# A change to a kernel

A Trainium2 kernel in raw Bass for eight cores. Each change is traced through the code before it is run; then its result is given, and at the end why.

## The inputs

From the reference program:

~~~python
kernel_name = 'mk_metaformer_d1_conv_nhwc512_r4_8652d1'
~~~

The reference program's inputs, by name, type and shape, before any split over the cores:

~~~text
x: float32 [32, 56, 56, 128]
L0_conv_w1: float32 [1, 1, 128, 64]
L0_conv_g1: float32 [64]
L0_conv_b1: float32 [64]
L0_conv_m1: float32 [64]
L0_conv_v1: float32 [64]
L0_conv_w2: float32 [3, 3, 2, 64]
L0_conv_g2: float32 [64]
L0_conv_b2: float32 [64]
L0_conv_m2: float32 [64]
L0_conv_v2: float32 [64]
L0_conv_w3: float32 [1, 1, 64, 128]
L0_conv_g3: float32 [128]
L0_conv_b3: float32 [128]
L0_conv_m3: float32 [128]
L0_conv_v3: float32 [128]
L0_ffn_Wa: float32 [3, 40, 40]
L0_ffn_ba: float32 [3, 40]
L0_ffn_Ws: float32 [3, 40, 40]
L0_ffn_bs: float32 [3, 40]
~~~

## The kernel

This version passes the check below. Parts that the changes do not touch are left out, as marked.

~~~python
from contextlib import ExitStack
import numpy as np
import concourse.bass as bass
from concourse import mybir
F32 = mybir.dt.float32
BF16 = mybir.dt.bfloat16
ALU = mybir.AluOpType
ACT = mybir.ActivationFunctionType
AX_X = mybir.AxisListType.X
P = 128
CORES = 8
BATCH_ALL, HEIGHT, WIDTH, C = 32, 56, 56, 128
BATCH = BATCH_ALL // CORES
CM = 64
HALF = CM // 2
PAIRS = BATCH // 2
NJ, NQ = 7, 8
NPAIR = (NJ + 1) // 2
NK, NO = 4, 2
RING = HEIGHT // (NK * NO)
GROUPS = PAIRS * RING
NT = NJ * P
NH = NT // NO
WPAD = 2
WROW = NJ * NQ * 2
WSLOT = WPAD + WROW
WLEN = RING * NK * WSLOT + 2 * WPAD
WIN_ROWS = (1, 2, 0, 3)
GE = 40
UNITS = 3
U0 = GE + 1
U1 = GE + 2
FW = 32
FB = UNITS * FW
NB = 3
NOUT = 6
YROWS = 32
YSTEP = 11
NIBBLE = 16
BN_EPS = 0.001
LN1_EPS, LN2_EPS = 1e-6, 1e-5
ROUND = float(2 ** 23)
BIG = float(2 ** 100)
F_NIB, F_HI, F_MID, F_LO, F_ONE, F_OFF = 0, 9, 15, 19, 21, 24
BEHIND = 5
ACT_TILES, ACT_FIRST, FIRST = 3, 2, 5
BASE_TILES, LAST_TILES, LAST = 1, 5, 4
LAST_FREE = 3
WARM = 6
KEEP_WARM = 5
STEPS = GROUPS + 12
FILLED, DRAINS = 6, 14
N_VAR = 1
N_LN = N_VAR + 4
N_RS = 3
N_FEAT = 17
F_READ = 5
N_POST = 10
K_ID, K_W16, K_IOTA, K_EPS, K_NHALF, K_PART = 0, 128, 176, 192, 206, 207
K_END = K_PART + 3
E_BN = K_END
E_W1 = E_BN + 4 * 4
EARLY = E_W1 + CM
# ... lines 64 to 68 left out
LATE = L_L2 + (2 * NB - 1) * YROWS
def build(nc, x, early, late, out):
    ctx = ExitStack()
    with ctx:
        def sb(name, shape, dt=F32):
            return ctx.enter_context(nc.sbuf_tensor(name, shape, dt))
        def sem(name):
            return ctx.enter_context(nc.semaphore(name))
# ... lines 77 to 84 left out
        l1_sb = late_sb[0:UNITS * U0, L_L1:L_L2].rearrange("p (s n) -> p s n", s=2)
        l2_sb = late_sb[0:UNITS * U1, L_L2:LATE].rearrange("p (b n) -> p b n", n=YROWS)
        warm = sb("warm", [P, 1])
        bn_scale = sb("bn_scale", [P, 4])
# ... lines 89 to 107 left out
        o_sb = sb("o_sb", [P, RING, NJ, C])
        feat = sb("feat", [P, RING, NB * FB], BF16)
        picks = sb("picks", [P, RING, NJ, 2])
        stats = sb("stats", [P, RING, 2, 2 * NPAIR, 3])
# ... lines 112 to 127 left out
        notadd = sb("notadd", [P, NJ])
        ft_sb = sb("ft_sb", [FB, 2, NB * P], BF16)
        h0_sb = sb("h0_sb", [UNITS * U0, 3, 4 * P])
        h1_sb = sb("h1_sb", [UNITS * U1, 5 * P])
        yt_sb = sb("yt_sb", [NB * YROWS, P])
        both = sb("both", [P, NJ, 3, 2])
        ysel = sb("ysel", [P, NJ, 3])
        yclip = sb("yclip", [P, NJ, 3])
        active = sb("active", [P, NJ])
        yround = sb("yround", [P, NJ, 2])
        target = sb("target", [P, NJ, 2])
        hot = sb("hot", [P, NJ, 2, NIBBLE])
        pt = ctx.enter_context(nc.psum_tensor("pt", [P, 1024], F32))
        p3 = ctx.enter_context(nc.psum_tensor("p3", [P, 1024], F32))
        p1 = ctx.enter_context(nc.psum_tensor("p1", [P, 512], F32))
        p2 = ctx.enter_context(nc.psum_tensor("p2", [P, 512], F32))
        ph0 = ctx.enter_context(nc.psum_tensor("ph0", [P, 512], F32))
        pm = ctx.enter_context(nc.psum_tensor("pm", [P, 512], F32))
        ph1 = pm
        pyt = p1[0:NB * YROWS, 0:P]
        py = pt[:, NT:NT + NB * YROWS]
        early_loaded = sem("early_loaded")
        late_loaded = sem("late_loaded")
        warm_ready = sem("warm_ready")
        x_loaded = [sem(f"x_loaded{v}") for v in range(RING)]
        rows_copied = [sem(f"rows_copied{v}") for v in range(RING)]
        out_stored = [sem(f"out_stored{v}") for v in range(RING)]
        bn_folded = sem("bn_folded")
        bn3_psum = sem("bn3_psum")
        setup_steps = sem("setup_steps")
        rings_cleared = sem("rings_cleared")
        stats1_taken = sem("stats1_taken")
        stats2_taken = sem("stats2_taken")
        ln_steps = sem("ln_steps")
        std_ready = sem("std_ready")
# ... lines 163 to 166 left out
        c1_psum = sem("c1_psum")
        win_ready = sem("win_ready")
        c2_psum = sem("c2_psum")
        h2_ready = sem("h2_ready")
        c3_psum = sem("c3_psum")
        x1_steps = sem("x1_steps")
        feat_steps = sem("feat_steps")
        ft_psum = sem("ft_psum")
# ... lines 175 to 178 left out
        h1_ready = sem("h1_ready")
        yt_psum = sem("yt_psum")
        yt_ready = sem("yt_ready")
        y_psum = sem("y_psum")
        base_ready = sem("base_ready")
# ... lines 184 to 187 left out
        CONV3_SETUP = BN3_DIAG + 1 + 2 * NO
        N_SETUP = CONV3_SETUP + 9 + UNITS + 2
        N_BN = 5
        N_CLEARED = 7
        BN_SCALE1, BN_SCALE2, BN_SCALE3 = 0, 2, 3
        def at(g, count, stage, *part):
            if 0 <= g < count:
                stage(g, *part)
        def base_tiles(g):
            return LAST_TILES if g >= GROUPS - LAST else BASE_TILES
        def act_tiles(g):
            return ACT_FIRST if 1 <= g < FIRST else ACT_TILES
        def feature_rows(g):
            return (p2 if g >= GROUPS - LAST_FREE else ph0)[0:FB, 0:NB * P // 2].bitcast(BF16)
        def layer0_bank(g, c):
            return p3[:, 512:1024] if c == 1 and g >= GROUPS - LAST_FREE else ph0
        with nc.Block() as block:
            @block.sync
            def _(sp):
                def load(g):
                    pair, v = divmod(g, RING)
                    if g >= RING:
                        sp.wait_ge(x1_steps, 2 * (g - RING + 1))
                    if g == 2:
                        sp.dma_start(late_sb[:], late).then_inc(late_loaded, 16)
                    sp.dma_start(x_sb[:, v].rearrange("p j c -> p (j c)"), x[g]).then_inc(x_loaded[v], 16)
                def copy_rows(g):
                    pair, v = divmod(g, RING)
                    sp.wait_ge(win_ready, 2 * g + 2)
                    k = NK * v
                    n = NK - 1 if v == RING - 1 else NK
                    sp.dma_start(win[CM:CM + HALF, :, WSLOT * (k + 1):WSLOT * (k + 1 + n)],
                                 win[HALF:CM, :, WSLOT * k:WSLOT * (k + n)]).then_inc(rows_copied[v], 16)
                    n = 1 if v == 0 else 0
                    sp.dma_start(win[CM + HALF:P, :, WSLOT * (k - 1 + n):WSLOT * (k + NK - 1)],
                                 win[0:HALF, :, WSLOT * (k + n):WSLOT * (k + NK)]).then_inc(rows_copied[v], 16)
                def store(g):
                    pair, v = divmod(g, RING)
                    sp.wait_ge(post_steps, N_POST * (g + 1))
                    sp.dma_start(out[g], o_sb[:, v].rearrange("p j c -> p (j c)")).then_inc(out_stored[v], 16)
                for step in range(STEPS):
                    if step < FILLED:
                        at(step, GROUPS, load)
                        at(step - 4, GROUPS, copy_rows)
                    elif step < DRAINS:
                        at(step, GROUPS, load)
                        at(step - 4, GROUPS, copy_rows)
                        at(step - 11, GROUPS, store)
                    else:
                        at(step - 4, GROUPS, copy_rows)
                        at(step - 11, GROUPS, store)
                for v in range(RING):
                    sp.wait_ge(out_stored[v], 16 * PAIRS)
            @block.tensor
            def _(pe):
                def warm_up(_):
                    for n in range(WARM):
                        nc.tensor.matmul(pm[:].rearrange("p (n c) -> p n c", c=P), ones[:], ones[:, None, :].to_broadcast([P, 4, P]),
                                         start=True, stop=True)
                def keep_warm(_):
                    nc.tensor.matmul(pm[:, 0:2 * P].rearrange("p (n c) -> p n c", c=P), ones[:], ones[:, None, :].to_broadcast([P, 2, P]),
                                     start=True, stop=True)
# ... lines 250 to 252 left out
                def spread_conv3(_):
                    pe.wait_ge(setup_steps, BN3_DIAG)
                    nc.tensor.matmul(p3[:, 0:2 * C], ones[:], diag[:], start=True, stop=True).then_inc(bn3_psum, 1)
                def transpose(g):
                    v = g % RING
                    pe.wait_ge(z_ready, g + 1)
                    pe.wait_ge(z_act_ready, g + 1)
                    if g >= 1:
                        pe.wait_ge(zt_ready, g)
                    shown = g - 8
                    if shown >= 0:
                        pe.wait_ge(post_steps, N_POST * shown + 1)
                    for j in range(NJ):
                        last = nc.tensor.transpose(pt[:, P * j:P * j + P], z_sb[:, v, j], ident)
                    last.then_inc(zt_psum, 1)
                def conv1(g):
                    v = g % RING
                    pe.wait_ge(zt_ready, g + 1)
                    if g >= 1:
                        pe.wait_ge(win_ready, 2 * g)
                    shown = min(g - 7, GROUPS - 1)
                    if shown >= 0:
                        pe.wait_ge(yt_ready, shown + 1)
                    for h in range(2):
                        for o in range(NO):
                            b = NO * h + o
                            last = nc.tensor.matmul(p1[32 * b:32 * b + 32, 0:NH].rearrange("p (j a) -> p j a", j=NJ),
                                                    w1_sb[:, HALF * h:HALF * h + HALF], zt_sb[:, v, :, 64 * o:64 * o + 64],
                                                    start=True, stop=True)
                    last.then_inc(c1_psum, 1)
                def conv2(g, dx):
                    pair, v = divmod(g, RING)
                    if dx == 0:
                        if g == 0:
                            pe.wait_ge(late_loaded, 16)
                        pe.wait_ge(win_ready, 2 * g + 2)
                        if v == 0:
                            pe.wait_ge(rows_copied[v], 32 * (pair + 1))
# ... lines 291 to 296 left out
                        rows = win[:, h, first:first + NK * WSLOT].rearrange("p (k a) -> p k a", a=WSLOT)[:, :, 0:WROW]
                        for o in range(NO):
                            b = NO * o + h
                            last = nc.tensor.matmul(p2[32 * b:32 * b + 32, 0:NH].rearrange("p (k a) -> p k a", k=NK),
                                                    v2_sb[:, h, dx + 1, HALF * o:HALF * o + HALF], rows,
                                                    start=(dx == 0), stop=(dx == -1))
                    if dx == -1:
                        last.then_inc(c2_psum, 1)
                def conv3(g):
                    v = g % RING
                    pe.wait_ge(h2_ready, 2 * (g + 1))
                    if g == 0:
                        pe.wait_ge(setup_steps, CONV3_SETUP)
                    if g >= 1:
                        pe.wait_ge(x1_steps, 2 * g - 1)
                    for j in range(NJ):
                        for o in range(NO):
                            last = nc.tensor.matmul(p3[CM * o:CM * o + CM, P * j:P * j + P], h2_sb[:, j, o], w3_sb[:, o],
                                                    start=True, stop=True)
                    last.then_inc(c3_psum, 1)
                def features(g):
                    v = g % RING
                    pe.wait_ge(feat_steps, N_FEAT * (g + 1))
                    if g == 0:
                        pe.wait_ge(setup_steps, N_SETUP)
                    if g >= GROUPS - LAST_FREE:
                        pe.wait_ge(h2_ready, 2 * GROUPS)
                        pe.wait_ge(ft_ready, g)
                    elif g >= 1:
                        pe.wait_ge(h0_ready, 3 * g)
                    for b in range(NB):
                        last = nc.tensor.transpose(feature_rows(g)[:, P * b:P * b + P], feat[:, v, FB * b:FB * b + FB], ident_bf[:])
                    last.then_inc(ft_psum, 1)
                def cols(c):
                    return (0, 2 * P) if c < 2 else (2 * P, P)
                def layer0(g, c):
                    v = g % RING
                    if c == 0:
                        pe.wait_ge(ft_ready, g + 1)
                    if c > 0 and g >= GROUPS - LAST_FREE:
                        if c == 1:
                            pe.wait_ge(x1_steps, 2 * GROUPS - 1)
                        else:
                            pe.wait_ge(h0_ready, 3 * g + 1)
                    elif c > 0 or g >= 1:
                        pe.wait_ge(h0_ready, 3 * g + c)
                    lo, n = cols(c)
                    for p in range(2):
                        last = nc.tensor.matmul(layer0_bank(g, c)[0:UNITS * U0, n * p:n * p + n], l0_sb[:, c, p], ft_sb[:, g % 2, lo:lo + n],
                                                start=True, stop=True)
                    last.then_inc(h0_psum, 1)
                def layer1(g, c):
                    if c == 0 and g >= 1:
                        pe.wait_ge(h1_ready, 2 * g)
                    if c == 2:
                        pe.wait_ge(h1_ready, 2 * g + 1)
                    pe.wait_ge(h0_ready, 3 * g + c + 1)
                    lo, n = cols(c)
                    first = 2 * P if c == 1 else 0
                    for p in range(2):
                        last = nc.tensor.matmul(ph1[0:UNITS * U1, first:first + n], l1_sb[:, p], h0_sb[:, c, n * p:n * p + n],
                                                start=(p == 0), stop=(p == 1))
                    last.then_inc(h1_psum, 1)
                def layer2(g):
                    v = g % RING
                    pe.wait_ge(h1_ready, 2 * g + 2)
                    if g >= 1:
                        pe.wait_ge(yt_ready, g)
                    newest = min(g + 6, GROUPS - 1)
                    if newest >= 0:
                        pe.wait_ge(win_ready, 2 * (newest + 1))
                    for c, b in ((0, 0), (0, 1), (2, 2), (1, 0), (1, 1)):
                        w = l2_sb[:, 2 * b + (c if b < 2 else 0)]
                        last = nc.tensor.matmul(pyt[YROWS * b:YROWS * (b + 1)], w, h1_sb[:, 2 * P * c + P * (b % 2):2 * P * c + P * (b % 2) + P],
                                                start=(c != 1), stop=(c != 0), skip_group_check=True)
                    last.then_inc(yt_psum, 1)
                def outputs(g):
                    v = g % RING
                    pe.wait_ge(yt_ready, g + 1)
                    if g >= 1:
                        pe.wait_ge(post_steps, N_POST * (g - 1) + 1)
                    t = min(g + 7, GROUPS - 1)
                    if t >= 0:
                        pe.wait_ge(zt_ready, t + 1)
                    nc.tensor.transpose(py, yt_sb[:], ident[0:NB * YROWS, 0:NB * YROWS]).then_inc(y_psum, 1)
                for step in range(STEPS):
                    if step < FILLED:
                        at(step - 2, GROUPS, transpose)
                        at(step - 5, GROUPS, conv2, 0)
                        at(step - 5, GROUPS, conv2, 1)
                        at(step - 3, 1, spread_conv3)
                        at(step - 5, GROUPS, conv2, -1)
                        at(step - 2, KEEP_WARM, keep_warm)
                        at(step - 2, GROUPS, conv1)
                        at(step - 5, GROUPS, conv3)
                    elif step < DRAINS:
                        at(step - 5, GROUPS, conv2, 0)
                        at(step - 8, GROUPS, features)
                        at(step - 9, GROUPS, layer1, 2)
                        at(step - 10, GROUPS, outputs)
                        at(step - 5, GROUPS, conv2, 1)
                        at(step - 8, GROUPS, layer0, 0)
                        at(step - 5, GROUPS, conv2, -1)
                        at(step - 2, GROUPS, transpose)
                        at(step - 8, GROUPS, layer1, 0)
                        at(step - 8, GROUPS, layer0, 1)
                        at(step - 9, GROUPS, layer2)
                        at(step - 2, KEEP_WARM, keep_warm)
                        at(step - 5, GROUPS, conv3)
                        at(step - 2, GROUPS, conv1)
                        at(step - 8, GROUPS, layer0, 2)
                        at(step - 8, GROUPS, layer1, 1)
                    else:
                        at(step - 8, GROUPS, features)
                        at(step - 5, GROUPS, conv2, 0)
                        at(step - 10, GROUPS, outputs)
                        at(step - 9, GROUPS, layer1, 2)
                        at(step - 8, GROUPS, layer0, 0)
                        at(step - 5, GROUPS, conv2, 1)
                        at(step - 2, GROUPS, transpose)
                        at(step - 5, GROUPS, conv2, -1)
                        at(step - 8, GROUPS, layer0, 1)
                        at(step - 9, GROUPS, layer2)
                        at(step - 8, GROUPS, layer1, 0)
                        at(step - 5, GROUPS, conv3)
                        at(step - 2, GROUPS, conv1)
                        at(step - 8, GROUPS, layer0, 2)
                        at(step - 8, GROUPS, layer1, 1)
            @block.scalar
            def _(act):
                act.dma_start(early_sb[:], early).then_inc(early_loaded, 16)
                act.wait_ge(warm_ready, 1)
                nc.scalar.activation(warm[:], warm[:], ACT.Sqrt)
                def zt_out(g):
                    v = g % RING
                    act.wait_ge(zt_psum, g + 1)
                    if g >= RING:
                        act.wait_ge(c1_psum, g - RING + 1)
                    nc.scalar.copy(zt_sb[:, v].rearrange("p j t -> p (j t)"), pt[:, 0:NT]).then_inc(zt_ready, 1)
                def win_out(g, h):
                    v = g % RING
                    if h == 0:
# ... lines 439 to 445 left out
                    dst = win[0:CM, h, WSLOT * NK * v:WSLOT * NK * (v + 1)].rearrange("p (k a) -> p k a", a=WSLOT)[:, :, WPAD:]
                    nc.scalar.activation(dst, p1[block, 0:NH].rearrange("p (a k) -> p k a", k=NK), ACT.Relu,
                                         scale=bn_scale[block, BN_SCALE1 + h:BN_SCALE1 + h + 1],
                                         bias=bn_bias[block, BN_SCALE1 + h:BN_SCALE1 + h + 1]).then_inc(win_ready, 1)
                def h2_out(g):
                    v = g % RING
                    act.wait_ge(c2_psum, g + 1)
                    if g >= 1:
                        act.wait_ge(c3_psum, g)
                    for o in range(NO):
                        rows = slice(CM * o, CM * o + CM)
                        nc.scalar.activation(h2_sb[rows, :, o].rearrange("p j (a k) -> p j a k", k=NK),
                                             p2[rows, 0:NH].rearrange("p (k j a) -> p j a k", k=NK, j=NJ), ACT.Relu,
                                             scale=bn_scale[rows, BN_SCALE2:BN_SCALE2 + 1],
                                             bias=bn_bias[rows, BN_SCALE2:BN_SCALE2 + 1]).then_inc(h2_ready, 1)
                def normalise_act(g, part):
                    v = g % RING
                    if part == 0:
                        act.wait_ge(rs_steps, N_RS * (g + 1))
                        if g >= RING:
                            act.wait_ge(x1_steps, 2 * (g - RING + 1))
                    for j in range(1) if part == 0 else range(1, act_tiles(g)):
                        last = nc.scalar.activation(z_sb[:, v, j], x_sb[:, v, j], ACT.Identity,
                                                    scale=rs_sb[:, v, 0, j:j + 1], bias=rs_sb[:, v, 1, j:j + 1])
                    if part == 1:
                        last.then_inc(z_act_ready, 1)
                def base_act(g, part):
                    v = g % RING
                    w = (v + BEHIND) % RING
                    if part == 0:
                        act.wait_ge(rs_steps, N_RS * (g + BEHIND + 1))
                        act.wait_ge(feat_steps, N_FEAT * g + F_READ)
                    half = (base_tiles(g) + 1) // 2
                    for j in range(half) if part == 0 else range(half, base_tiles(g)):
                        nc.scalar.activation(o_sb[:, v, j], o_sb[:, v, j], ACT.Identity,
                                             scale=rs_sb[:, w, 2, NJ + j:NJ + j + 1],
                                             bias=rs_sb[:, w, 1, NJ + j:NJ + j + 1]).then_inc(base_act_ready, 1)
                def ft_out(g):
                    v = g % RING
                    act.wait_ge(ft_psum, g + 1)
                    if g >= 2:
                        act.wait_ge(h0_psum, 3 * (g - 1))
                    nc.scalar.copy(ft_sb[:, g % 2], feature_rows(g)).then_inc(ft_ready, 1)
                def h0_out(g, c):
                    v = g % RING
                    n = 4 * P if c < 2 else 2 * P
                    act.wait_ge(h0_psum, 3 * g + c + 1)
                    if g >= 1:
                        act.wait_ge(h1_psum, 3 * (g - 1) + c + 1)
                    nc.scalar.activation(h0_sb[:, c, 0:n], layer0_bank(g, c)[0:UNITS * U0, 0:n], ACT.Relu).then_inc(h0_ready, 1)
                def h1_out(g, part):
                    lo, n = ((0, 4 * P), (4 * P, P))[part]
                    act.wait_ge(h1_psum, 3 * g + 2 + part)
                    if g >= 1:
                        act.wait_ge(yt_psum, g)
                    nc.scalar.activation(h1_sb[:, lo:lo + n], ph1[0:UNITS * U1, 0:n], ACT.Relu).then_inc(h1_ready, 1)
                def yt_out(g):
                    v = g % RING
                    act.wait_ge(yt_psum, g + 1)
                    if g >= 1:
                        act.wait_ge(y_psum, g)
                    nc.scalar.copy(yt_sb[:], pyt).then_inc(yt_ready, 1)
                def roots(n):
                    w = n % RING
                    act.wait_ge(ln_steps, N_LN * n + N_VAR)
                    nc.scalar.activation(std[:], veps[:, w], ACT.Sqrt).then_inc(std_ready, 1)
                for step in range(STEPS):
                    if step < FILLED:
                        at(step - 2, GROUPS, normalise_act, 0)
                        at(step - 2, GROUPS, normalise_act, 1)
                        at(step - 1, GROUPS + BEHIND, roots)
                        at(step - 3, GROUPS, win_out, 0)
                        at(step - 3, GROUPS, win_out, 1)
                        at(step - 2, GROUPS, zt_out)
                        at(step - 5, GROUPS, h2_out)
                    elif step < DRAINS:
                        at(step - 2, GROUPS, normalise_act, 0)
                        at(step - 9, GROUPS, h1_out, 0)
                        at(step - 2, GROUPS, normalise_act, 1)
                        at(step - 8, GROUPS, ft_out)
                        at(step - 3, GROUPS, win_out, 0)
                        at(step - 9, GROUPS, h1_out, 1)
                        at(step - 3, GROUPS, win_out, 1)
                        at(step - 8, GROUPS, h0_out, 0)
                        at(step - 5, GROUPS, h2_out)
                        at(step - 8, GROUPS, base_act, 0)
                        at(step - 8, GROUPS, base_act, 1)
                        at(step - 2, GROUPS, zt_out)
                        at(step - 1, GROUPS + BEHIND, roots)
                        at(step - 9, GROUPS, yt_out)
                        at(step - 8, GROUPS, h0_out, 1)
                        at(step - 8, GROUPS, h0_out, 2)
                    else:
                        at(step - 3, GROUPS, win_out, 0)
                        at(step - 8, GROUPS, base_act, 0)
                        at(step - 8, GROUPS, base_act, 1)
                        at(step - 9, GROUPS, h1_out, 0)
                        at(step - 8, GROUPS, ft_out)
                        at(step - 2, GROUPS, normalise_act, 0)
                        at(step - 2, GROUPS, normalise_act, 1)
                        at(step - 9, GROUPS, h1_out, 1)
                        at(step - 8, GROUPS, h0_out, 0)
                        at(step - 3, GROUPS, win_out, 1)
                        at(step - 5, GROUPS, h2_out)
                        at(step - 2, GROUPS, zt_out)
                        at(step - 1, GROUPS + BEHIND, roots)
                        at(step - 8, GROUPS, h0_out, 1)
                        at(step - 9, GROUPS, yt_out)
                        at(step - 8, GROUPS, h0_out, 2)
            @block.gpsimd
            def _(pool):
                nc.gpsimd.memset(ones[:], 1.0).then_inc(rings_cleared, 1)
                pads = win[:, :, WSLOT:-WSLOT - 2 * WPAD].rearrange("p h (k a) -> p h k a", a=WSLOT)[:, :, :, 0:WPAD]
                nc.gpsimd.memset(pads, 0.0).then_inc(rings_cleared, 1)
                nc.gpsimd.memset(win[:, :, 0:WSLOT], 0.0).then_inc(rings_cleared, 1)
                nc.gpsimd.memset(win[:, :, -WSLOT - 2 * WPAD:], 0.0).then_inc(rings_cleared, 1)
                nc.gpsimd.memset(feat[:], 0.0).then_inc(rings_cleared, 1)
                nc.gpsimd.memset(h2_sb[:], 0.0).then_inc(rings_cleared, 1)
                nc.gpsimd.memset(l0_sb[:], 0.0).then_inc(rings_cleared, 1)
                pool.wait_ge(early_loaded, 16)
                gain, shift, mean, var = (bn_sb[:, n] for n in range(4))
                nc.gpsimd.tensor_scalar(bn_tmp[:], var, 1.0, BN_EPS, ALU.mult, ALU.add).then_inc(bn_folded, 1)
                pool.wait_ge(bn_folded, 1)
                nc.gpsimd.tensor_tensor(bn_bias[:], bn_tmp[:], neg_half.to_broadcast([P, 4]), ALU.pow).then_inc(bn_folded, 1)
# ... lines 570 to 575 left out
                def scales(n):
                    w = n % RING
                    pool.wait_ge(ln_steps, N_LN * (n + 1))
                    nc.gpsimd.tensor_scalar(rs_sb[:, w, 3].rearrange("p (n j) -> p n j", n=2), stats[:, w, :, 0:NJ, 1], -1.0, 1.0,
                                            ALU.mult, ALU.mult).then_inc(rs_steps, 1)
                    nc.gpsimd.tensor_scalar(rs_sb[:, w, 2], rs_sb[:, w, 0], 1.0, 1.0, ALU.mult, ALU.add).then_inc(rs_steps, 1)
                    pool.wait_ge(rs_steps, N_RS * n + 1)
                    nc.gpsimd.tensor_tensor(rs_sb[:, w, 1], rs_sb[:, w, 0], rs_sb[:, w, 3], ALU.mult).then_inc(rs_steps, 1)
                def base_pool(g, part):
# ... lines 585 to 590 left out
                    half = (first + NJ) // 2
                    for j in range(first, half) if part == 0 else range(half, NJ):
                        last = nc.gpsimd.tensor_scalar(o_sb[:, v, j], o_sb[:, v, j], rs_sb[:, w, 2, NJ + j:NJ + j + 1],
                                                       rs_sb[:, w, 1, NJ + j:NJ + j + 1], ALU.mult, ALU.add)
                    if part == 1:
                        last.then_inc(base_ready, 1)
                def normalise(g):
                    v = g % RING
                    pool.wait_ge(rs_steps, N_RS * (g + 1))
                    if g >= RING:
                        pool.wait_ge(x1_steps, 2 * (g - RING + 1))
                    pool.nop(nofuse=True)
                    for j in range(act_tiles(g), NJ):
                        last = nc.gpsimd.tensor_scalar(z_sb[:, v, j], x_sb[:, v, j], rs_sb[:, v, 0, j:j + 1],
                                                       rs_sb[:, v, 1, j:j + 1], ALU.mult, ALU.add)
                    last.then_inc(z_ready, 1)
                for step in range(STEPS):
                    if step < FILLED:
                        at(step, GROUPS + BEHIND, scales)
                        at(step, GROUPS, normalise)
                    elif step < DRAINS:
                        at(step - 8, GROUPS, base_pool, 1)
                        at(step, GROUPS + BEHIND, scales)
                        at(step, GROUPS, normalise)
                        at(step - 7, GROUPS, base_pool, 0)
                    else:
                        at(step - 8, GROUPS, base_pool, 1)
                        at(step, GROUPS + BEHIND, scales)
                        at(step - 7, GROUPS, base_pool, 0)
            @block.vector
            def _(dve):
# ... lines 622 to 624 left out
                def fold_conv3(_):
                    dve.wait_ge(bn_folded, N_BN)
                    nc.vector.tensor_scalar(diag[:, 0:C], ident, bn_scale[:, BN_SCALE3:BN_SCALE3 + 1], None, ALU.mult).then_inc(setup_steps, 1)
                    nc.vector.tensor_scalar(diag[:, C:2 * C], ident, bn_bias[:, BN_SCALE3:BN_SCALE3 + 1], None, ALU.mult).then_inc(setup_steps, 1)
                def split_conv3(_):
                    k = BN3_DIAG
                    dve.wait_ge(late_loaded, 16)
                    dve.wait_ge(rings_cleared, N_CLEARED)
                    dve.wait_ge(bn3_psum, 1)
                    nc.vector.tensor_tensor(w3_sb[:], w3_raw[:, None, :].to_broadcast([P, NO, C]),
                                            p3[:, None, 0:C].to_broadcast([P, NO, C]), ALU.mult).then_inc(setup_steps, 1)
                    dve.wait_ge(setup_steps, k + 1)
                    for o in range(NO):
                        row = CM * (1 - o)
                        nc.vector.tensor_copy(w3_sb[row:row + 1, o], p3[row:row + 1, C:2 * C]).then_inc(setup_steps, 1)
                        nc.vector.memset(h2_sb[row:row + 1, :, o], 1.0).then_inc(setup_steps, 1)
                def split_layer0(_):
# ... lines 642 to 670 left out
                def pair_of(tiles, i):
                    if 2 * i + 1 < NJ:
                        return tiles[:, 2 * i:2 * i + 2].rearrange("p t c -> p c t")
                    return tiles[:, 2 * i, :, None].to_broadcast([P, C, 2])
                def stats1(g, i):
                    pair, v = divmod(g, RING)
                    if i == 0:
                        dve.wait_ge(x_loaded[v], 16 * (pair + 1))
                    last = nc.vector.bn_stats(stats[:, v, 0, 2 * i:2 * i + 2].rearrange("p t s -> p (t s)"), pair_of(x_sb[:, v], i))
                    if i == NPAIR - 1:
                        last.then_inc(stats1_taken, 1)
                def stats2(g, i):
                    v = g % RING
                    if i == 0:
                        dve.wait_ge(x1_steps, 2 * (g + 1))
                    last = nc.vector.bn_stats(stats[:, (v + BEHIND) % RING, 1, 2 * i:2 * i + 2].rearrange("p t s -> p (t s)"),
                                              pair_of(o_sb[:, v], i))
                    if i == NPAIR - 1:
                        last.then_inc(stats2_taken, 1)
                def moments(n):
                    w = n % RING
                    if n == 0:
                        dve.wait_ge(early_loaded, 16)
                    dve.wait_ge(stats1_taken, min(n, GROUPS - 1) + 1)
                    if n >= BEHIND:
                        dve.wait_ge(stats2_taken, n - BEHIND + 1)
                    if n >= RING:
                        dve.wait_ge(z_ready, n - RING + 1)
                        dve.wait_ge(z_act_ready, n - RING + 1)
                    nc.vector.scalar_tensor_tensor(veps[:, w].rearrange("p (n j) -> p n j", n=2), stats[:, w, :, 0:NJ, 2], 1.0 / C,
                                                   eps.rearrange("p (n j) -> p n j", n=2), ALU.mult, ALU.add).then_inc(ln_steps, 1)
                def inverse(n, part):
                    w = n % RING
                    k = N_LN * n + N_VAR
                    if part == 0:
                        dve.wait_ge(std_ready, n + 1)
                        nc.vector.reciprocal(inv[:], std[:]).then_inc(ln_steps, 1)
                    elif part == 1:
                        dve.wait_ge(ln_steps, k + 1)
                        nc.vector.scalar_tensor_tensor(half_sq[:], inv[:], -0.5, inv[:], ALU.mult, ALU.mult).then_inc(ln_steps, 1)
                    elif part == 2:
                        dve.wait_ge(ln_steps, k + 2)
                        nc.vector.tensor_tensor(near_one[:], half_sq[:], veps[:, w], ALU.mult).then_inc(ln_steps, 1)
                    else:
                        dve.wait_ge(ln_steps, k + 3)
                        old = n - RING - BEHIND
# ... lines 717 to 720 left out
                def residual(g, part):
                    pair, v = divmod(g, RING)
                    z = z_sb[:, v].rearrange("p j c -> p (j c)")
                    if part == 0:
                        dve.wait_ge(c3_psum, g + 1)
                        nc.vector.tensor_tensor(z, p3[:, 0:NT], z, ALU.add).then_inc(x1_steps, 1)
                    else:
                        dve.wait_ge(x1_steps, 2 * g + 1)
                        if g >= RING:
                            dve.wait_ge(out_stored[v], 16 * pair)
                        nc.vector.scalar_tensor_tensor(o_sb[:, v].rearrange("p j c -> p (j c)"), z, 0.0, x_sb[:, v].rearrange("p j c -> p (j c)"),
                                                       ALU.max, ALU.add).then_inc(x1_steps, 1)
                def features(g, part):
                    v = g % RING
# ... lines 735 to 738 left out
                    def spread(ap, n):
                        return ap[:, :, :, None].to_broadcast([P, NJ, ap.shape[2], n])
                    def each(ap, n):
                        return ap[:, :, None].to_broadcast([P, NJ, n])
                    if part == 0:
                        dve.wait_ge(ln_steps, N_LN * (g + BEHIND + 1))
                        nc.vector.tensor_tensor(tvar[:], veps[:, w, NJ:], rs_sb[:, w, 0, NJ:], ALU.mult).then_inc(feat_steps, 1)
                        dve.wait_ge(rs_steps, N_RS * (g + BEHIND + 1))
                        nc.vector.tensor_tensor(cen[:], o_sb[:, v, :, 45:47], each(rs_sb[:, w, 3, NJ:], 2), ALU.add).then_inc(feat_steps, 1)
                    elif part == 1:
                        dve.wait_ge(feat_steps, k + 1)
                        nc.vector.scalar_tensor_tensor(thr[:], tvar[:], 0.5, stats[:, w, 1, 0:NJ, 1], ALU.mult, ALU.add).then_inc(feat_steps, 1)
                        dve.wait_ge(feat_steps, k + 2)
                        nc.vector.tensor_tensor(yv[:], cen[:], each(rs_sb[:, w, 0, NJ:], 2), ALU.mult).then_inc(feat_steps, 1)
                    elif part == 2:
                        dve.wait_ge(feat_steps, k + 3)
                        nc.vector.scalar_tensor_tensor(flags[:], o_sb[:, v, :, 0:64], 1.0, each(thr[:], 64),
# ... lines 756 to 759 left out
                        nc.vector.tensor_copy(f[:, :, F_HI:F_MID].rearrange("p t (a n) -> p t a n", n=3), spread(yv[:], 3)).then_inc(feat_steps, 1)
                    elif part == 3:
                        if g == 0:
                            dve.wait_ge(setup_steps, N_SETUP)
# ... lines 764 to 770 left out
                        nc.vector.tensor_tensor(m[:, :, 0], flags[:, :, 0], flags[:, :, 1], ALU.mult).then_inc(feat_steps, 1)
                    elif part == 4:
                        dve.wait_ge(feat_steps, k + 7)
                        nc.vector.tensor_reduce(best[:], hits[:].rearrange("p t (a n) -> p t a n", n=NIBBLE), AX_X, ALU.min).then_inc(feat_steps, 1)
                        dve.wait_ge(feat_steps, k + 8)
                        nc.vector.tensor_copy(f[:, :, F_MID:F_LO].rearrange("p t (a n) -> p t a n", n=2), spread(rest[:], 2)).then_inc(feat_steps, 1)
                        dve.wait_ge(feat_steps, k + 9)
                        nc.vector.tensor_tensor(notadd[:], flags[:, :, 0], m[:, :, 0], ALU.subtract).then_inc(feat_steps, 1)
                    elif part == 5:
                        dve.wait_ge(feat_steps, k + 10)
                        nc.vector.tensor_scalar(some[:], best[:], 0.0, None, ALU.is_lt).then_inc(feat_steps, 1)
# ... lines 782 to 784 left out
                        nc.vector.tensor_tensor(m[:, :, 1], notadd[:], flags[:, :, 2], ALU.mult).then_inc(feat_steps, 1)
                    else:
                        dve.wait_ge(feat_steps, k + 13)
                        nc.vector.scalar_tensor_tensor(f[:, :, F_NIB:F_HI].rearrange("p t (a n) -> p t a n", n=3), spread(best[:], 3), float(NIBBLE),
# ... lines 789 to 791 left out
                def post(g, part):
# ... lines 793 to 795 left out
                    if part == 0:
# ... lines 797 to 799 left out
                        nc.vector.tensor_tensor(active[:], m[:, :, 0], m[:, :, 1], ALU.add).then_inc(post_steps, 1)
                    elif part == 1:
                        dve.wait_ge(post_steps, k + 1)
                        nc.vector.tensor_tensor(ysel[:], both[:, :, :, 0], both[:, :, :, 1], ALU.add).then_inc(post_steps, 1)
                    elif part == 2:
                        dve.wait_ge(post_steps, k + 3)
                        nc.vector.tensor_scalar(yclip[:], ysel[:], 0.0, float(NIBBLE - 1), ALU.max, ALU.min).then_inc(post_steps, 1)
                    elif part == 3:
                        dve.wait_ge(post_steps, k + 4)
                        nc.vector.tensor_scalar(yround[:], yclip[:, :, 0:2], ROUND, ROUND, ALU.add, ALU.subtract).then_inc(post_steps, 1)
                    elif part == 4:
                        dve.wait_ge(post_steps, k + 5)
                        nc.vector.scalar_tensor_tensor(target[:], yround[:], 1.0, active[:, :, None].to_broadcast([P, NJ, 2]),
                                                             ALU.add, ALU.mult).then_inc(post_steps, 1)
                    elif part == 5:
                        dve.wait_ge(post_steps, k + 6)
                        nc.vector.tensor_tensor(hot[:], iota1[:, None, None, :].to_broadcast([P, NJ, 2, NIBBLE]),
# ... lines 817 to 909 left out
def _constants():
    k = np.zeros((P, K_END), np.float32)
    k[:, K_ID:K_ID + P] = np.eye(P)
    k[:, K_W16:K_W16 + 48] = np.tile(np.arange(-16, 0), 3)
    k[:, K_IOTA:K_IOTA + 16] = np.arange(1, 17)
    k[:, K_EPS:K_EPS + NJ] = LN1_EPS
    k[:, K_EPS + NJ:K_EPS + 2 * NJ] = LN2_EPS
    k[:, K_NHALF] = -0.5
    for row, part in _feature_parts():
        for t in range(UNITS):
            k[FW * t + row, K_PART + part] = 1.0
    return k
def _feature_parts():
    rows = [(F_NIB + 3 * a + n, n) for a in range(3) for n in range(3)]
    rows += [(F_HI + 3 * a + n, n) for a in range(2) for n in range(3)]
    rows += [(F_MID + 2 * a + n, n) for a in range(2) for n in range(2)]
    rows += [(F_LO + a, 0) for a in range(2)]
    rows += [(F_ONE + n, n) for n in range(3)]
    rows += [(F_OFF + a, 0) for a in range(2)]
    return rows
# ... lines 930 to 947 left out
def _place(inputs):
# ... lines 949 to 951 left out
    for n, part in enumerate("gbmv"):
        p1, p2, p3 = f[part + "1"], f[part + "2"], f[part + "3"]
        bn[:, n, 0] = np.tile(p1[:HALF], 4)
        bn[:, n, 1] = np.tile(p1[HALF:], 4)
        bn[:, n, 2] = np.tile(p2, 2)
# ... lines 957 to 965 left out
    l0 = np.tile(_layer0(W, bias).transpose(2, 0, 1, 3), (UNITS, 1, 1, 1))
# ... lines 967 to 973 left out
        def head(t, m, row, which):
            l2[t, :GE, m, row] = W[p][2][which]
            l2[t, GE + p, m, row] = bias[p][2][which]
# ... lines 977 to 992 left out
    w3 = np.tile(f["w3"].reshape(CM, C), (NO, 1))
# ... lines 994 to 996 left out
IMAGE_DIMS = (PAIRS, 2, RING, NK, NO, NJ, NQ, C)
GROUP_ORDER = (0, 2, 4, 6, 1, 3, 5, 7)
def _to_groups(images):
    return np.ascontiguousarray(images.reshape(IMAGE_DIMS).transpose(GROUP_ORDER)).reshape(GROUPS, P, NT)
def _from_groups(groups):
    dims = [IMAGE_DIMS[d] for d in GROUP_ORDER]
    return groups.reshape(dims).transpose(np.argsort(GROUP_ORDER)).reshape(BATCH, HEIGHT, WIDTH, C)
def kernel(**inputs):
    import concourse.bacc as bacc
    from concourse.bass_utils import run_bass_kernel_spmd as run
    nc = bacc.Bacc("TRN2", target_bir_lowering=False, num_devices=CORES)
    weights = {f"{n}_dram": a for n, a in _place({n: a for n, a in inputs.items() if n != "x"}).items()}
    x = np.asarray(inputs["x"]).reshape(CORES, BATCH, HEIGHT, WIDTH, C)
    per_core = [{"x_dram": _to_groups(x[core]), **weights} for core in range(CORES)]
    args = [nc.dram_tensor(n, a.shape, mybir.dt.from_np(a.dtype), kind="ExternalInput").ap() for n, a in per_core[0].items()]
    args.append(nc.dram_tensor("out_dram", (GROUPS, P, NT), F32, kind="ExternalOutput").ap())
    build(nc, *args)
    results = run(nc, per_core, core_ids=list(range(CORES))).results
    return np.concatenate([_from_groups(r["out_dram"]) for r in results], axis=0)
~~~

## The check

Each version is built for the chip and then run in the instruction-level simulator with its race detector on. The run must end, and the outputs must be finite and agree with the reference within bounds. A version can fail by a data race, a semaphore race, a deadlock, NaN or inf, wrong values, a read of memory that it has not written, or a refusal by the build. The simulator fills memory that was never written with NaN and refuses most reads of bytes that still belong to an earlier tile.

## Change 1, to the kernel above

~~~diff
--- before.py
+++ after.py
@@ -144,7 +144,7 @@
         ph0 = ctx.enter_context(nc.psum_tensor("ph0", [P, 512], F32))
         pm = ctx.enter_context(nc.psum_tensor("pm", [P, 512], F32))
         ph1 = pm
-        pyt = p1[0:NB * YROWS, 0:P]
+        pyt = p3[0:NB * YROWS, NT:NT + P]
         py = pt[:, NT:NT + NB * YROWS]
         early_loaded = sem("early_loaded")
         late_loaded = sem("late_loaded")
@@ -200,7 +200,7 @@
         def feature_rows(g):
             return (p2 if g >= GROUPS - LAST_FREE else ph0)[0:FB, 0:NB * P // 2].bitcast(BF16)
         def layer0_bank(g, c):
-            return p3[:, 512:1024] if c == 1 and g >= GROUPS - LAST_FREE else ph0
+            return p1[:] if c == 1 and g >= GROUPS - LAST_FREE else ph0
         with nc.Block() as block:
             @block.sync
             def _(sp):
@@ -270,9 +270,6 @@
                     pe.wait_ge(zt_ready, g + 1)
                     if g >= 1:
                         pe.wait_ge(win_ready, 2 * g)
-                    shown = min(g - 7, GROUPS - 1)
-                    if shown >= 0:
-                        pe.wait_ge(yt_ready, shown + 1)
                     for h in range(2):
                         for o in range(NO):
                             b = NO * h + o
@@ -309,6 +306,9 @@
                         pe.wait_ge(setup_steps, CONV3_SETUP)
                     if g >= 1:
                         pe.wait_ge(x1_steps, 2 * g - 1)
+                    shown = g - 4
+                    if shown >= 0:
+                        pe.wait_ge(yt_ready, shown + 1)
                     for j in range(NJ):
                         for o in range(NO):
                             last = nc.tensor.matmul(p3[CM * o:CM * o + CM, P * j:P * j + P], h2_sb[:, j, o], w3_sb[:, o],
@@ -335,7 +335,7 @@
                         pe.wait_ge(ft_ready, g + 1)
                     if c > 0 and g >= GROUPS - LAST_FREE:
                         if c == 1:
-                            pe.wait_ge(x1_steps, 2 * GROUPS - 1)
+                            pe.wait_ge(win_ready, 2 * GROUPS)
                         else:
                             pe.wait_ge(h0_ready, 3 * g + 1)
                     elif c > 0 or g >= 1:
@@ -362,9 +362,8 @@
                     pe.wait_ge(h1_ready, 2 * g + 2)
                     if g >= 1:
                         pe.wait_ge(yt_ready, g)
-                    newest = min(g + 6, GROUPS - 1)
-                    if newest >= 0:
-                        pe.wait_ge(win_ready, 2 * (newest + 1))
+                    newest = min(g + 3, GROUPS - 1)
+                    pe.wait_ge(x1_steps, 2 * newest + 1)
                     for c, b in ((0, 0), (0, 1), (2, 2), (1, 0), (1, 1)):
                         w = l2_sb[:, 2 * b + (c if b < 2 else 0)]
                         last = nc.tensor.matmul(pyt[YROWS * b:YROWS * (b + 1)], w, h1_sb[:, 2 * P * c + P * (b % 2):2 * P * c + P * (b % 2) + P],
@@ -391,19 +390,19 @@
                         at(step - 5, GROUPS, conv3)
                     elif step < DRAINS:
                         at(step - 5, GROUPS, conv2, 0)
+                        at(step - 5, GROUPS, conv2, 1)
+                        at(step - 5, GROUPS, conv2, -1)
                         at(step - 8, GROUPS, features)
                         at(step - 9, GROUPS, layer1, 2)
                         at(step - 10, GROUPS, outputs)
-                        at(step - 5, GROUPS, conv2, 1)
                         at(step - 8, GROUPS, layer0, 0)
-                        at(step - 5, GROUPS, conv2, -1)
                         at(step - 2, GROUPS, transpose)
                         at(step - 8, GROUPS, layer1, 0)
                         at(step - 8, GROUPS, layer0, 1)
                         at(step - 9, GROUPS, layer2)
                         at(step - 2, KEEP_WARM, keep_warm)
+                        at(step - 2, GROUPS, conv1)
                         at(step - 5, GROUPS, conv3)
-                        at(step - 2, GROUPS, conv1)
                         at(step - 8, GROUPS, layer0, 2)
                         at(step - 8, GROUPS, layer1, 1)
                     else:
@@ -511,47 +510,47 @@
                     nc.scalar.activation(std[:], veps[:, w], ACT.Sqrt).then_inc(std_ready, 1)
                 for step in range(STEPS):
                     if step < FILLED:
-                        at(step - 2, GROUPS, normalise_act, 0)
-                        at(step - 2, GROUPS, normalise_act, 1)
                         at(step - 1, GROUPS + BEHIND, roots)
-                        at(step - 3, GROUPS, win_out, 0)
-                        at(step - 3, GROUPS, win_out, 1)
+                        at(step - 2, GROUPS, zt_out)
+                        at(step - 1, GROUPS, normalise_act, 0)
+                        at(step - 1, GROUPS, normalise_act, 1)
+                        at(step - 2, GROUPS, win_out, 0)
+                        at(step - 2, GROUPS, win_out, 1)
+                        at(step - 5, GROUPS, h2_out)
+                    elif step < DRAINS:
+                        at(step - 8, GROUPS, ft_out)
+                        at(step - 9, GROUPS, h1_out, 1)
+                        at(step - 8, GROUPS, h0_out, 0)
+                        at(step - 1, GROUPS + BEHIND, roots)
                         at(step - 2, GROUPS, zt_out)
                         at(step - 5, GROUPS, h2_out)
-                    elif step < DRAINS:
-                        at(step - 2, GROUPS, normalise_act, 0)
-                        at(step - 9, GROUPS, h1_out, 0)
-                        at(step - 2, GROUPS, normalise_act, 1)
-                        at(step - 8, GROUPS, ft_out)
-                        at(step - 3, GROUPS, win_out, 0)
-                        at(step - 9, GROUPS, h1_out, 1)
-                        at(step - 3, GROUPS, win_out, 1)
-                        at(step - 8, GROUPS, h0_out, 0)
-                        at(step - 5, GROUPS, h2_out)
+                        at(step - 9, GROUPS, yt_out)
+                        at(step - 8, GROUPS, h0_out, 1)
+                        at(step - 2, GROUPS, win_out, 0)
+                        at(step - 2, GROUPS, win_out, 1)
+                        at(step - 8, GROUPS, h0_out, 2)
+                        at(step - 1, GROUPS, normalise_act, 0)
+                        at(step - 8, GROUPS, h1_out, 0)
+                        at(step - 1, GROUPS, normalise_act, 1)
                         at(step - 8, GROUPS, base_act, 0)
                         at(step - 8, GROUPS, base_act, 1)
+                    else:
+                        at(step - 8, GROUPS, ft_out)
+                        at(step - 9, GROUPS, h1_out, 1)
+                        at(step - 8, GROUPS, h0_out, 0)
                         at(step - 2, GROUPS, zt_out)
                         at(step - 1, GROUPS + BEHIND, roots)
+                        at(step - 5, GROUPS, h2_out)
+                        at(step - 8, GROUPS, h0_out, 1)
                         at(step - 9, GROUPS, yt_out)
-                        at(step - 8, GROUPS, h0_out, 1)
+                        at(step - 1, GROUPS, normalise_act, 0)
+                        at(step - 2, GROUPS, win_out, 0)
+                        at(step - 2, GROUPS, win_out, 1)
                         at(step - 8, GROUPS, h0_out, 2)
-                    else:
-                        at(step - 3, GROUPS, win_out, 0)
+                        at(step - 1, GROUPS, normalise_act, 1)
+                        at(step - 8, GROUPS, h1_out, 0)
                         at(step - 8, GROUPS, base_act, 0)
                         at(step - 8, GROUPS, base_act, 1)
-                        at(step - 9, GROUPS, h1_out, 0)
-                        at(step - 8, GROUPS, ft_out)
-                        at(step - 2, GROUPS, normalise_act, 0)
-                        at(step - 2, GROUPS, normalise_act, 1)
-                        at(step - 9, GROUPS, h1_out, 1)
-                        at(step - 8, GROUPS, h0_out, 0)
-                        at(step - 3, GROUPS, win_out, 1)
-                        at(step - 5, GROUPS, h2_out)
-                        at(step - 2, GROUPS, zt_out)
-                        at(step - 1, GROUPS + BEHIND, roots)
-                        at(step - 8, GROUPS, h0_out, 1)
-                        at(step - 9, GROUPS, yt_out)
-                        at(step - 8, GROUPS, h0_out, 2)
             @block.gpsimd
             def _(pool):
                 nc.gpsimd.memset(ones[:], 1.0).then_inc(rings_cleared, 1)
~~~

### Trace

1. Hunks in order.
- `pyt` moves from p1 to `p3[0:96, 896:1024]`, in p3's second bank.
- `layer0_bank` for c=1 and g>=11 moves from p3's second bank to p1.
- `conv1` loses its `yt_ready` wait.
- `conv3` gains `yt_ready, shown + 1` with shown = g-4.
- `layer0` c=1 late wait becomes `win_ready, 2 * GROUPS`.
- `layer2` swaps its `win_ready` wait for `x1_steps, 2 * newest + 1` with newest = min(g+3, 13).
- PE middle order: the conv2 parts go together, and conv1 goes before conv3.
- ACT order is rewritten in all three phases; normalise_act goes to step-1, win_out to step-2, h1_out part 0 to step-8.

2. Sizes. RING=7, GROUPS=14, NT=896, NH=448, STEPS=26. p3 has 1024 fp32 columns, so two banks split at 512. `pyt` occupies 896..1023, all inside the second bank. conv3 tiles j=4..6 occupy 512..895 there, disjoint in columns. PSUM stays at eight banks. p1 is [128, 512]; layer0 c=1 writes 123 rows, columns 0..511, which fits.

3. Do the flags of layer2 and conv3 disturb each other? The Trainium skill's PSUM page says a `first_mm` clears the bits of the bank on the written quadrants, not the data. layer2 runs (0,0), (0,1), (2,2), (1,0), (1,1) with blocks on quadrants 0, 1, 2. No conv3 stands between a start and its accumulation, and matmuls complete in order. conv3's matmuls each start and stop alone. Closed.

4. Can layer2 write p3 while the Vector engine reads it? `residual` part 0 reads `p3[:, 0:NT]`, both banks. At step s, layer2 takes g=s-9 and precedes conv3(s-5) in the middle and drain orders. The newest conv3 already issued is s-6 = g+3. layer2(0) at step 9 waits x1_steps 7, which is residual(3) part 0. layer2(5) at step 14 waits 17, residual(8). layer2(10) to (13) wait 27, residual(13). Each read of p3 issued so far is finished. Closed by `pe.wait_ge(x1_steps, 2 * newest + 1)`.

5. Can conv3 or the next residual meet yt_out's read of `pyt`? conv3(4) at step 9 waits yt_ready 1, yt_out(0). conv3(13) at step 18 waits yt_ready 10, yt_out(9), the newest layer2 before it. residual(g) follows conv3(g) through `c3_psum`, so it also follows yt_out(g-4). layer2(g) itself waits `yt_ready, g`. All three engines are kept off the bank at different times. Closed.

6. Is p1 free for layer0(11,1)? Its other users are now conv1 and win_out. conv1(13) is at PE step 15 and layer0(11,1) at step 19. `win_ready, 28` is reached after both halves of win_out(13). For g=12, the earlier read is h0_out(11,1); layer1(11,1), ahead on PE, waited `h0_ready, 3 * g + c + 1` = 35, which counts that read. Dropping conv1's `yt_ready` is consistent, since p1 no longer holds `pyt`.

7. Does the middle step s close without a cycle? PE begins conv2(s-5): win_out(s-5) was in ACT step s-3. The left-out lines of conv2 and win_out are not guessed at. features(s-8) feeds ft_out. layer1(s-9,2) waits h1_ready 2(s-9)+1, from h1_out(s-9,0) in ACT step s-1. outputs(s-10) needs yt_out(s-10) and zt_out(s-3), both in step s-1. layer0(s-8,0) then feeds h0_out(s-8,0). transpose(s-2) needs z_act_ready s-1, from normalise_act(s-2) in step s-1.

8. Continuing: layer1(s-8,0) needs h1_out(s-9,1) and h0_out(s-8,0), both early in ACT step s. layer2(s-9) needs h1_ready 2(s-9)+2, also given. conv1(s-2) needs zt_out(s-2), before win_out in ACT, and win_out(s-3) from the step before. conv3(s-5) needs h2_out(s-5) and yt_out(s-9), both issued ahead of win_out. layer0(s-8,2) needs h0_out(s-8,1). h1_out(s-8,0) waits h1_psum 3g+2, from layer1(s-8,1) at PE's end, which needs only h0_out(s-8,1). No cycle shows.

9. Drain order: conv3 now precedes conv1, and ACT has h2_out, h0_out(.,1), yt_out before win_out. conv3's new wait is met without win_out. At step 14, normalise_act(13,0) precedes win_out(12); transpose(13) is only at step 15. Closed. The ACT move across phase borders: step 5 does normalise_act(4), win_out(3), step 6 does 5 and 4; step 13 does h1_out(5,0), step 14 does h1_out(5,1) then (6,0). None is skipped or repeated.

10. First trips: step 1 roots(0), normalise_act(0); step 2 roots(1), zt_out(0), normalise_act(1), win_out(0). PE step 2 does transpose(0), keep_warm, conv1(0), so win_out(0) is fed. spread_conv3 at PE step 3 sits behind transpose(1), whose z_act and zt_ready are both from ACT step 2, before roots(2). At PE step 5 conv2(0) needs the copies after win_out(0), long issued.

11. roots(s-1) now stands before h2_out(s-5) in the middle. Could its moments(s-1) depend on that h2_out? moments(n) needs stats2(n-5), so residual(s-6), conv3(s-6), at PE step s-1. By data there is no cycle. The Vector loop's order is left out: were residual(s-5) queued ahead of moments(s-1), a hang would follow. That remains an open risk, not shown. The old filling phase already had roots before h2_out.

12. Does normalise_act(s-1,0), before h1_out(s-8,0), add a cycle? It needs scales(s-1), hence inverse(s-1) and roots(s-1), already issued. The old order also ran normalise_act(s-1,0) before h1_out(s-8,0), at the start of step s+1. The precedence is unchanged.

13. Reuse with earlier ACT work: z_sb is guarded by `x1_steps, 2 * (g - RING + 1)`; zt_sb by c1_psum; h1_sb by `yt_psum, g`; `std` by the cumulative ln_steps count, which includes the prior reciprocal. ph1 columns 0..127 for c=2 wait h1_ready 2g+1. keep_warm last writes pm at step 6, layer1 first at step 8. copy_rows(g) follows win_out(g), which follows h2_out(g-3) on the strict FIFO of ACT, so conv2 of the old ring lap is done.

14. Weighing: the riskiest new access is layer2's write into the bank that residual reads, closed by the x1_steps wait with newest = g+3 and by conv3's yt_ready. The one residual doubt is the unseen Vector order against the moved roots. The forecast is a pass.

Verdict before the run: it passes the check (chance of passing: 80 in 100).

### Result

The version passed the check. It also gave the right result on a Trainium2 chip.

## Why change 1 passed

A near version failed with a data race:

~~~text
PsumBankConflict: PSUM bank conflict (core 0): PE WRITE(p3) and the earlier DVE READ(p3) both use PSUM bank 3, partitions 0-31, and nothing orders them: the earlier instruction is DVE instruction #157 and engine PE is only synchronized with DVE instructions through #155.
Prior Instruction I-2509 : DVE TensorTensor wait:S[c3_psum]>=4 out=[dt.float32@z_sb_set+2688:[[6272, 128], [1, 896]]] in=[dt.float32@p3_set:[[1024, 128], [1, 896]], dt.float32@z_sb_set+2688:[[6272, 128], [1, 896]]] op=AluOpType.add  update:S[x1_steps]++1
[cut]
~~~

From that version to this one:

~~~diff
--- before.py
+++ after.py
@@ -307,4 +307,7 @@
                     if g >= 1:
                         pe.wait_ge(x1_steps, 2 * g - 1)
+                    shown = g - 4
+                    if shown >= 0:
+                        pe.wait_ge(yt_ready, shown + 1)
                     for j in range(NJ):
                         for o in range(NO):
@@ -360,4 +363,6 @@
                     if g >= 1:
                         pe.wait_ge(yt_ready, g)
+                    newest = min(g + 3, GROUPS - 1)
+                    pe.wait_ge(x1_steps, 2 * newest + 1)
                     for c, b in ((0, 0), (0, 1), (2, 2), (1, 0), (1, 1)):
                         w = l2_sb[:, 2 * b + (c if b < 2 else 0)]
~~~

The riskiest move is `pyt = p3[0:NB * YROWS, NT:NT + P]`. Its columns 896..1023 share p3's second bank with columns 512..895, which `residual` part 0 reads on DVE. Disjoint columns do not help: the Trainium skill's PSUM page keeps two engines apart per bank and quadrant.

The near version's message names the DVE read waiting on `c3_psum>=4`, at z_sb offset 2688 = 3 × 896, so it is `residual(3, 0)`. The PE writer is not named, but among the printed writes to this bank only `layer2(0)`, block 0, on partitions 0-31, fits. It runs at step 9 before conv3(4), whose own wait for 7 on `x1_steps` puts itself and every later PE write behind `residual(3, 0)`. The PE's last wait on `x1_steps` was conv3(3)'s for 5, which covers `residual(2, 0)` only.

Here `pe.wait_ge(x1_steps, 2 * newest + 1)` makes `layer2(0)` wait for 7, which `residual(3, 0)` supplies. Later trips keep the same distance, since conv3(g+3) is the newest issued, and newest stops at 13.

The other added wait, `yt_ready, shown + 1` in conv3, keeps conv3(g) behind the ACT read of `pyt` by yt_out(g-4). Without it `h2_ready` does not cover that read, because h2_out precedes yt_out on ACT. That wait removed alone: not run.

The trace in hindsight. The forecast was right, decided by steps 4 and 5, whose counts 7, 17, 27 and 10 recompute.

Step 9, "conv3 now precedes conv1": the drain list is not edited and had that order before.

Step 12, "The precedence is unchanged": true up to s=12. For s=13 and 14 the old drain ran `h1_out` part 0 before `normalise_act` part 0; the new order reverses it.

Step 13, win_out(g) "follows h2_out(g-3)": false for g=3, where the filling list has h2_out last. Ring reuse starts at g=7, so the conclusion stands.

Steps 7 and 11 met left-out lines (conv2, win_out, the Vector order). The pass settles step 11's possible hang in the simulator, and the chip run gave the right result.

To carry over. When a PSUM tile moves into a bank that another engine reads at other columns, check by bank that its writer waits for the newest such read already enabled, and that the bank's next writer waits for the moved tile's own reader.
